# A change to a kernel

A Trainium2 kernel in Tile for eight cores. Each change is traced through the code before it is run; then its result is given, and at the end why.

## The reference

~~~python
import numpy as np
import jax
import jax.numpy as jnp
def _softmax(x, axis=-1):
    return jax.nn.softmax(x, axis=axis)
def _gelu(x):
    return jax.nn.gelu(x, approximate=True)
def _silu(x):
    return jax.nn.silu(x)
def _sigmoid(x):
    return jax.nn.sigmoid(x)
def _layernorm(x, axis=-1, eps=1e-05):
    m = jnp.mean(x, axis=axis, keepdims=True)
    v = jnp.var(x, axis=axis, keepdims=True)
    return (x - m) / jnp.sqrt(v + eps)
def _scatter_add(tgt, idx, src, axis=0):
    return tgt.at[idx].add(src)
def _segment_sum(src, seg, n):
    return jax.ops.segment_sum(src, seg, n)
kernel_name = 'mk_prb_d1_jaxref_r8_dca872'
def setup_float32(seed: int=0):
    np.random.seed(seed)
    _w = jnp.asarray
    def _L0_attn_setup():
        import jax, jax.numpy as jnp
        import numpy as np
        EMB = 128
        HEADS = 16
        HEAD_SIZE = EMB // HEADS
        B, T = (2, 256)
        key = jax.random.key(0)
        k1, k2, k3 = jax.random.split(key, 3)
        x = jax.random.normal(k1, (B, T, EMB), dtype=jnp.float32)
        w_qkv = jax.random.normal(k2, (EMB, 3 * EMB), dtype=jnp.float32) * EMB ** (-0.5)
        w_proj = jax.random.normal(k3, (EMB, EMB), dtype=jnp.float32) * EMB ** (-0.5)
        b_proj = jnp.zeros((EMB,), dtype=jnp.float32)
        return {'x': x, 'w_qkv': w_qkv, 'w_proj': w_proj, 'b_proj': b_proj}
    _L0_attn_in = _L0_attn_setup()
    def _L0_ffn_setup():
        import jax, jax.numpy as jnp
        import numpy as np
        HIDDEN = 128
        INTER = 512
        N_EXPERTS = 8
        TOP_K = 2
        INIT_STD = 0.02
        key = jax.random.key(0)
        ks = jax.random.split(key, 6)
        x = jax.random.normal(ks[0], (2, 128, HIDDEN), dtype=jnp.float32)
        Wg = jax.random.normal(ks[1], (N_EXPERTS, HIDDEN), dtype=jnp.float32) * INIT_STD
        W1 = jax.random.normal(ks[2], (N_EXPERTS, HIDDEN, INTER), dtype=jnp.float32) * INIT_STD
        b1 = jnp.zeros((N_EXPERTS, INTER), dtype=jnp.float32)
        W2 = jax.random.normal(ks[3], (N_EXPERTS, INTER, HIDDEN), dtype=jnp.float32) * INIT_STD
        b2 = jnp.zeros((N_EXPERTS, HIDDEN), dtype=jnp.float32)
        return {'x': x, 'Wg': Wg, 'W1': W1, 'b1': b1, 'W2': W2, 'b2': b2}
    _L0_ffn_in = _L0_ffn_setup()
    _d = {'L0_attn_x': _L0_attn_in['x'], 'L0_attn_w_qkv': _L0_attn_in['w_qkv'], 'L0_attn_w_proj': _L0_attn_in['w_proj'], 'L0_attn_b_proj': _L0_attn_in['b_proj'], 'L0_ffn_Wg': _L0_ffn_in['Wg'], 'L0_ffn_W1': _L0_ffn_in['W1'], 'L0_ffn_b1': _L0_ffn_in['b1'], 'L0_ffn_W2': _L0_ffn_in['W2'], 'L0_ffn_b2': _L0_ffn_in['b2']}
    _x0 = _d['L0_attn_x']
    _d['L0_attn_x'] = jax.random.normal(jax.random.fold_in(jax.random.key(0), 1), (4, 1024, 128), dtype=_x0.dtype)
    del _x0
    return _d
def reference_float32(L0_attn_x, L0_attn_w_qkv, L0_attn_w_proj, L0_attn_b_proj, L0_ffn_Wg, L0_ffn_W1, L0_ffn_b1, L0_ffn_W2, L0_ffn_b2):
    def _L0_attn_ref(x, w_qkv, w_proj, b_proj):
        import jax, jax.numpy as jnp
        import numpy as np
        EMB = 128
        HEADS = 16
        HEAD_SIZE = EMB // HEADS
        B, T = (2, 256)
        Bb, Tt, C = x.shape
        qkv = x @ w_qkv
        q, k, v = jnp.split(qkv, 3, axis=-1)
        q = q.reshape(Bb, Tt, HEADS, HEAD_SIZE).transpose(0, 2, 1, 3)
        k = k.reshape(Bb, Tt, HEADS, HEAD_SIZE).transpose(0, 2, 1, 3)
        v = v.reshape(Bb, Tt, HEADS, HEAD_SIZE).transpose(0, 2, 1, 3)
        scale = HEAD_SIZE ** (-0.5)
        wei = jnp.einsum('bhqd,bhkd->bhqk', q, k) * scale
        causal = jnp.tril(jnp.ones((Tt, Tt), dtype=bool))
        wei = jnp.where(causal, wei, -jnp.inf)
        wei = jax.nn.softmax(wei, axis=-1)
        out = jnp.einsum('bhqk,bhkd->bhqd', wei, v)
        out = out.transpose(0, 2, 1, 3).reshape(Bb, Tt, C)
        out = out @ w_proj + b_proj
        return out
    def _L0_ffn_ref(x, Wg, W1, b1, W2, b2):
        import jax, jax.numpy as jnp
        import numpy as np
        HIDDEN = 128
        INTER = 512
        N_EXPERTS = 8
        TOP_K = 2
        INIT_STD = 0.02
        orig_shape = x.shape
        xt = x.reshape(-1, HIDDEN)
        T = xt.shape[0]
        logits = xt @ Wg.T
        topk_logits, topk_idx = jax.lax.top_k(logits, TOP_K)
        w = jax.nn.softmax(topk_logits, axis=-1)
        rows = jnp.arange(T)[:, None]
        gates = jnp.zeros((T, N_EXPERTS), xt.dtype).at[rows, topk_idx].add(w)
        h = jnp.einsum('th,ehi->tei', xt, W1) + b1
        h = jax.nn.gelu(h, approximate=False)
        o = jnp.einsum('tei,eih->teh', h, W2) + b2
        y = jnp.einsum('te,teh->th', gates, o)
        return y.reshape(orig_shape)
    x = L0_attn_x
    xn = _layernorm(x, axis=-1)
    x = x + _L0_attn_ref(xn, L0_attn_w_qkv, L0_attn_w_proj, L0_attn_b_proj) + _L0_ffn_ref(xn, L0_ffn_Wg, L0_ffn_W1, L0_ffn_b1, L0_ffn_W2, L0_ffn_b2)
    return x
_drawn_inputs = setup_float32
def setup_float32(seed=0):
    import zlib
    import numpy as np
    out = dict(_drawn_inputs(seed))
    spreads = {'L0_attn_b_proj': (0.0, 0.1), 'L0_ffn_b1': (0.0, 0.483), 'L0_ffn_b2': (0.0, 0.1)}
    factors = {}
    for name, (base, spread) in spreads.items():
        noise = np.random.default_rng([zlib.crc32(name.encode()), seed]).standard_normal(out[name].shape)
        drawn = base * np.exp(spread * noise) if base else spread * noise
        out[name] = jnp.asarray(drawn.astype(out[name].dtype))
    for name, factor in factors.items():
        out[name] = (out[name] * factor).astype(out[name].dtype)
    return out
def setup_inputs():
    return {k: jnp.asarray(v).astype(jnp.bfloat16) for k, v in setup_float32(0).items()}
def reference(**inputs):
    out = reference_float32(**{k: v.astype(jnp.float32) for k, v in inputs.items()})
    return jax.tree.map(lambda v: v.astype(jnp.bfloat16), out)
~~~

## The kernel

This version passes the check below.

~~~python
import contextlib
import concourse.bass as bass
import concourse.tile as tile
from concourse import mybir
from concourse.masks import make_identity
BF = mybir.dt.bfloat16
F32 = mybir.dt.float32
I32 = mybir.dt.int32
ACTF = mybir.ActivationFunctionType
ALU = mybir.AluOpType
ET = mybir.EngineType
AX = mybir.AxisListType
PSUM = bass.MemoryType.PSUM
SCALE = 8 ** -0.5
BOUND = 70.0
CAP = 192
def input_shard_spec():
    return {"L0_attn_x": (("core_a", "core_b"), None, None)}
def kernel(tc, ins, outs):
    nc = tc.nc
    x = ins["L0_attn_x"]
    wqkv, wproj, bproj = ins["L0_attn_w_qkv"], ins["L0_attn_w_proj"], ins["L0_attn_b_proj"]
    Wg, W1, b1, W2, b2 = (ins["L0_ffn_" + k] for k in ("Wg", "W1", "b1", "W2", "b2"))
    out = outs[0]
    with contextlib.ExitStack() as st:
        cst = st.enter_context(tc.tile_pool(name="cst", bufs=1))
        pp = st.enter_context(tc.tile_pool(name="pp", bufs=4))
        sm = st.enter_context(tc.tile_pool(name="sm", bufs=2))
        psS = st.enter_context(tc.tile_pool(name="psS", bufs=2, space=PSUM))
        psA = st.enter_context(tc.tile_pool(name="psA", bufs=1, space=PSUM))
        def misc(shape, dt, name):
            return psA.tile(shape, dt, name=name, tag="misc")
        xin = cst.tile([128, 8, 128], BF, name="xin")
        xv = x[0].rearrange("(g j p) c -> g p j c", g=2, j=4)
        nc.sync.dma_start(out=xin[:, 0:2, :], in_=xv[0, :, 0:2, :])
        nc.scalar.dma_start(out=xin[:, 2:4, :], in_=xv[0, :, 2:4, :])
        wq = cst.tile([128, 384], BF, name="wq")
        nc.sync.dma_start(out=wq[:], in_=wqkv[:, :])
        nc.scalar.dma_start(out=xin[:, 4:8, :], in_=xv[1])
        wg = cst.tile([8, 128], BF, name="wg")
        nc.sync.dma_start(out=wg[:], in_=Wg[:, :])
        wp = cst.tile([128, 128], BF, name="wp")
        wpv = wproj.rearrange("(i jh r) c -> jh i r c", i=4, jh=2)
        for jh in range(2):
            nc.sync.dma_start(out=wp[64 * jh:64 * jh + 64, :], in_=wpv[jh])
        b2p = cst.tile([9, 128], BF, name="b2p")
        nc.sync.dma_start(out=b2p[0:8, :], in_=b2[:, :])
        nc.sync.dma_start(out=b2p[8:9, :], in_=bproj[:].unsqueeze(0))
        par_sp = nc.sync.partition_id() % 2
        xo = cst.tile([128, 4, 128], BF, name="xo")
        xov = x[0].rearrange("(c p two) d -> two p c d", p=128, two=2)
        nc.sync.dma_start(out=xo[:], in_=xov[bass.ds(par_sp, 1), :, :, :].squeeze(0))
        b1s = cst.tile([128, 512], BF, name="b1s")
        nc.gpsimd.memset(b1s[:].bitcast(F32), 0.0)
        nc.sync.dma_start(out=b1s[0:8, :], in_=b1[:, :])
        w1 = cst.tile([128, 8, 512], BF, name="w1")
        w2 = cst.tile([128, 8, 4, 128], BF, name="w2")
        for g in range(2):
            nc.sync.dma_start(out=w1[:, 4 * g:4 * g + 4, :], in_=W1[4 * g:4 * g + 4].rearrange("e h i -> h e i"))
            nc.sync.dma_start(out=w2[:, 4 * g:4 * g + 4], in_=W2[4 * g:4 * g + 4].rearrange("e (k p) h -> p e k h", p=128))
        regs = {}
        warm = cst.tile([128, 512], BF, name="warm")
        epst = cst.tile([128, 1], F32, name="epst")
        dmy = cst.tile([128, 1], F32, name="dmy")
        iot = cst.tile([128, 258], F32, name="iot")
        nc.gpsimd.iota(iot[:], pattern=[[1, 258]], base=0, channel_multiplier=-1, allow_small_or_imprecise_dtypes=True)
        ident = cst.tile([128, 128], BF, name="ident")
        msk = cst.tile([128, 64], BF, name="msk")
        ut = cst.tile([128, 128], BF, name="ut")
        def first():
            nc.vector.memset(warm[:], 0.0)
            regs["t"] = nc.tensor.partition_id() % 2
            wps = psA.tile([128, 512], F32, name="wps", tag="acc")
            for k in range(9):
                nc.tensor.matmul(wps[:], lhsT=warm[:, 0:128], rhs=warm[:], start=True, stop=True)
            nc.vector.memset(epst[:], 1e-5)
            nc.vector.memset(dmy[:], 0.0)
            regs["v"] = nc.vector.partition_id() % 2
            nc.vector.tensor_scalar(out=ident[:], in0=iot[:, 0:128], scalar1=0.0, scalar2=None, op0=ALU.is_equal)
            nc.vector.tensor_scalar(out=msk[:], in0=iot[:, 0:130].rearrange("p (q two) -> p two q", two=2)[:, bass.ds(regs["v"], 1), 0:64].squeeze(1),
                                    scalar1=0.0, scalar2=None, op0=ALU.is_ge)
        cm = cst.tile([128, 4, 4, 4, 8], BF, name="cm")
        nc.gpsimd.memset(cm[:].bitcast(F32), 0.0)
        for j in range(4):
            nc.gpsimd.memset(cm[:, j, :, j, :], 1.0)
        vz = cst.tile([128, 8, 8, 4, 16], BF, name="vz")
        def vz_fill(g):
            nc.gpsimd.memset(vz[:, 4 * g:4 * g + 4].bitcast(F32), 0.0)
            for kb in range(4 * g, 4 * g + 4):
                nc.gpsimd.memset(vz[:, kb, :, 1:3, 8:16], 1.0)
        wv = cst.tile([128, 8, 2, 8], BF, name="wv")
        for jl in range(2):
            nc.gpsimd.tensor_copy(out=wv[:, :, 1 - jl, :], in_=wq[:, 256:384].rearrange("c (a jl d) -> c a jl d", jl=2, d=8)[:, :, jl, :])
        vz_fill(0)
        ioe = cst.tile([128, 8], F32, name="ioe")
        nc.gpsimd.iota(ioe[:], pattern=[[1, 8]], base=0, channel_multiplier=0, allow_small_or_imprecise_dtypes=True)
        iop = cst.tile([128, 1], F32, name="iop")
        nc.gpsimd.iota(iop[:], pattern=[[1, 1]], base=0, channel_multiplier=1, allow_small_or_imprecise_dtypes=True)
        blk = cst.tile([128, 16], BF, name="blk")
        nc.gpsimd.memset(blk[:], 1.0)
        nc.gpsimd.affine_select(out=blk[:], in_=blk[:], pattern=[[-8, 16]], compare_op=ALU.is_ge, fill=0.0, base=0, channel_multiplier=1)
        nc.gpsimd.affine_select(out=blk[:], in_=blk[:], pattern=[[8, 16]], compare_op=ALU.is_ge, fill=0.0, base=7, channel_multiplier=-1)
        vz_fill(1)
        ios = cst.tile([128, CAP, 8], BF, name="ios")
        nc.gpsimd.iota(ios[:], pattern=[[1, CAP], [0, 8]], base=0, channel_multiplier=0, allow_small_or_imprecise_dtypes=True)
        ones = cst.tile([128, 128], BF, name="ones")
        nc.gpsimd.memset(ones[:], 1.0)
        iop2 = cst.tile([128, 1], F32, name="iop2")
        nc.gpsimd.iota(iop2[0:64, :], pattern=[[1, 1]], base=128, channel_multiplier=1, allow_small_or_imprecise_dtypes=True)
        nc.gpsimd.iota(iop2[64:128, :], pattern=[[1, 1]], base=128, channel_multiplier=1, allow_small_or_imprecise_dtypes=True)
        ohe = cst.tile([128, 8, CAP], BF, name="ohe")
        nc.gpsimd.memset(ohe[:], 1.0)
        nc.gpsimd.affine_select(out=ohe[:], in_=ohe[:], pattern=[[1, 8], [0, CAP]], compare_op=ALU.is_equal, fill=0.0, base=0, channel_multiplier=-1)
        wz = cst.tile([128, 4, 128], BF, name="wz")
        def make_wz():
            nc.vector.tensor_tensor(out=wz[:], in0=cm[:].rearrange("p j a b d -> p j (a b d)"),
                                    in1=wq[:, 0:128].unsqueeze(1).broadcast_to([128, 4, 128]), op=ALU.mult)
        stt = cst.tile([128, 8, 6], F32, name="stt")
        mv = cst.tile([128, 8, 2], F32, name="mv")
        rs = cst.tile([128, 8], F32, name="rs")
        nb = cst.tile([128, 8], F32, name="nb")
        xn = cst.tile([128, 8, 128], BF, name="xn")
        xnT = cst.tile([128, 2, 512], BF, name="xnT")
        kT = cst.tile([128, 1024], BF, name="kT")
        qz = cst.tile([128, 4, 512], BF, name="qz")
        MAGIC = float(0x5f3759df - 0x400000)
        def ln_stats(*js):
            for j in js:
                nc.vector.bn_stats(out=stt[:, j, :], in_=xin[:, j, :])
            for j in js:
                nc.vector.bn_aggr(out=mv[:, j, :], in_=stt[:, j, :])
        def ln_norm_first():
            sd = sm.tile([128, 4], F32, name="sd")
            nc.scalar.activation(out=sd[:], in_=mv[:, 0:4, 1], func=ACTF.Sqrt, bias=epst[:, 0:1])
            ln_stats(4)
            nc.vector.reciprocal(out=rs[:, 0:4], in_=sd[:])
            nc.vector.scalar_tensor_tensor(out=nb[:, 0:4], in0=mv[:, 0:4, 0], scalar=-1.0, in1=rs[:, 0:4], op0=ALU.mult, op1=ALU.mult)
            for j in (0, 2, 3):
                nc.vector.tensor_scalar(out=xn[:, j, :], in0=xin[:, j, :], scalar1=mv[:, j, 0:1], scalar2=rs[:, j:j + 1],
                                        op0=ALU.subtract, op1=ALU.mult)
            nc.scalar.activation(out=xn[:, 1, :], in_=xin[:, 1, :], func=ACTF.Identity, scale=rs[:, 1:2], bias=nb[:, 1:2])
            nc.scalar.activation(out=dmy[:], in_=dmy[:], func=ACTF.Exp)
        w4 = cst.tile([128, 4], F32, name="w4")
        si = cst.tile([128, 4], I32, name="si")
        y0 = cst.tile([128, 4], F32, name="y0")
        ya = cst.tile([128, 4], F32, name="ya")
        t4 = cst.tile([128, 4], F32, name="t4")
        def ln_seed():
            nc.vector.tensor_scalar(out=w4[:], in0=mv[:, 4:8, 1], scalar1=1e-5, scalar2=0.5, op0=ALU.add, op1=ALU.mult)
            nc.vector.tensor_scalar(out=si[:], in0=w4[:].bitcast(I32), scalar1=1, scalar2=None, op0=ALU.logical_shift_right)
            nc.vector.tensor_scalar(out=y0[:].bitcast(I32), in0=si[:], scalar1=-1.0, scalar2=MAGIC, op0=ALU.mult, op1=ALU.add)
        def ln_newton(it):
            y, o = (y0[:], ya[:]) if it == 0 else (ya[:], rs[:, 4:8])
            nc.vector.tensor_tensor(out=t4[:], in0=y, in1=y, op=ALU.mult)
            nc.vector.tensor_tensor(out=t4[:], in0=t4[:], in1=w4[:], op=ALU.mult)
            nc.vector.scalar_tensor_tensor(out=o, in0=t4[:], scalar=1.5, in1=y, op0=ALU.subtract, op1=ALU.mult)
        def ln_norm():
            for j in range(4, 8):
                nc.vector.tensor_scalar(out=xn[:, j, :], in0=xin[:, j, :], scalar1=mv[:, j, 0:1], scalar2=rs[:, j:j + 1],
                                        op0=ALU.subtract, op1=ALU.mult)
        def xn_transpose(g):
            tp = misc([128, 512], BF, "tp")
            for j in range(4):
                nc.tensor.transpose(tp[:, 128 * j:128 * j + 128], xn[:, 4 * g + j, :], ident[:])
            return tp
        def xn_evac(g, tp):
            nc.vector.tensor_copy(out=xnT[:, g], in_=tp[:])
        def all_cols(g):
            return xnT[:, g]
        def own_cols(g, par):
            return xnT[:, g].rearrange("c (n two) -> c two n", two=2)[:, bass.ds(par, 1)].squeeze(1)
        def qk(g):
            o = 512 * g
            pk = psS.tile([128, 3, 512], F32, name="pk", tag="S")
            nc.tensor.matmul(pk[:, 0, :], lhsT=wq[:, 128:256], rhs=all_cols(g), start=True, stop=True)
            for j in range(4):
                nc.tensor.matmul(pk[:, 1 + j // 2, 256 * (j % 2):256 * (j % 2) + 256], lhsT=wz[:, j, :], rhs=own_cols(g, regs["t"]), start=True, stop=True)
            return pk
        def qk_evac(g, pk):
            o = 512 * g
            nc.vector.tensor_copy(out=kT[:, o:o + 512], in_=pk[:, 0, :])
            for u in range(2):
                nc.scalar.copy(out=qz[:, 2 * u:2 * u + 2, 256 * g:256 * g + 256], in_=pk[:, 1 + u, :].rearrange("p (j n) -> p j n", j=2))
        def qk_late(g):
            o = 512 * g
            pk = misc([128, 512], F32, "pkl")
            nc.tensor.matmul(pk[:], lhsT=wq[:, 128:256], rhs=all_cols(g), start=True, stop=True)
            nc.vector.tensor_copy(out=kT[:, o:o + 512], in_=pk[:])
            for u in range(2):
                pk = misc([128, 2, 256], F32, "pkq")
                for j in range(2):
                    nc.tensor.matmul(pk[:, j, :], lhsT=wz[:, 2 * u + j, :], rhs=own_cols(g, regs["t"]), start=True, stop=True)
                nc.vector.tensor_copy(out=qz[:, 2 * u:2 * u + 2, 256 * g:256 * g + 256], in_=pk[:])
        def vv(g):
            o = 512 * g
            pv = misc([128, 4, 128], F32, "pv")
            for k in range(4):
                nc.tensor.matmul(pv[:, k, :], lhsT=all_cols(g)[:, 128 * k:128 * k + 128], rhs=wv[:].rearrange("c a s d -> c (a s d)"), start=True, stop=True)
            nc.vector.tensor_copy(out=vz[:, 4 * g:4 * g + 4, :, 1:3, 0:8].rearrange("p k a s d -> p (k a) s d"),
                                  in_=pv[:].rearrange("p k (a s d) -> p (k a) s d", s=2, d=8))
        xq = cst.tile([128, 512], BF, name="xq")
        gt = cst.tile([128, 4, 9], F32, name="gt")
        gT = cst.tile([9, 512], BF, name="gT")
        pm = cst.tile([128, 4, 8], BF, name="pm")
        sel = cst.tile([128, 4, 8], BF, name="sel")
        gb = cst.tile([128, 4, 9], BF, name="gb")
        cnt = cst.tile([1, 1], F32, name="cnt")
        D = [cst.tile([128, CAP, 8], BF, name="D%d" % c) for c in range(4)]
        xno = cst.tile([128, 4, 128], BF, name="xno")
        xg = cst.tile([128, 8, CAP], BF, name="xg")
        gbx = cst.tile([128, 8, 512], BF, name="gbx")
        grx = cst.tile([128, 4, 512], BF, name="grx")
        pT = cst.tile([8, 512], BF, name="pT")
        pb = cst.tile([128, 8, 512], BF, name="pb")
        pr = cst.tile([128, 4, 512], BF, name="pr")
        GT = cst.tile([128, 12, 512], BF, name="GT")
        osb = cst.tile([128, 12, 128], BF, name="osb")
        pdr = [nc.dram_tensor("slot_rows%d" % k, [8, 512], BF) for k in range(2)]
        unsafe = cst.tile([1, 1], I32, name="unsafe")
        def gating():
            for g in range(2):
                nc.vector.tensor_copy(out=xq[:, 256 * g:256 * g + 256], in_=own_cols(g, regs["v"]))
            wgT = cst.tile([128, 8], BF, name="wgT")
            tg = misc([128, 8], BF, "tg")
            nc.tensor.transpose(tg[:], wg[:], ident[0:8, 0:8])
            nc.vector.tensor_copy(out=wgT[:], in_=tg[:])
            pg = misc([128, 4, 8], F32, "pg")
            for c in range(4):
                nc.tensor.matmul(pg[:, c, :], lhsT=xq[:, 128 * c:128 * (c + 1)], rhs=wgT[:], start=True, stop=True)
            lg = cst.tile([128, 4, 8], F32, name="lg")
            nc.vector.tensor_copy(out=lg[:], in_=pg[:])
            mx = cst.tile([128, 4, 8], F32, name="mx")
            mi = cst.tile([128, 4, 8], mybir.dt.uint32, name="mi")
            for c in range(4):
                nc.vector.max(out=mx[:, c, :], in_=lg[:, c, :])
                nc.vector.max_index(out=mi[:, c, :], in_max=mx[:, c, :], in_values=lg[:, c, :])
            mif = cst.tile([128, 4, 2], F32, name="mif")
            nc.vector.tensor_copy(out=mif[:], in_=mi[:, :, 0:2])
            dl = cst.tile([128, 4], F32, name="dl")
            nc.vector.tensor_tensor(out=dl[:], in0=mx[:, :, 1], in1=mx[:, :, 0], op=ALU.subtract)
            ed = cst.tile([128, 4], F32, name="ed")
            nc.scalar.activation(out=ed[:], in_=dl[:], func=ACTF.Exp)
            wt = cst.tile([128, 4, 2], F32, name="wt")
            e1 = cst.tile([128, 4], F32, name="e1")
            nc.vector.tensor_scalar(out=e1[:], in0=ed[:], scalar1=1.0, scalar2=None, op0=ALU.add)
            nc.vector.reciprocal(out=wt[:, :, 0], in_=e1[:])
            nc.vector.tensor_tensor(out=wt[:, :, 1], in0=wt[:, :, 0], in1=ed[:], op=ALU.mult)
            nc.gpsimd.memset(gt[:], 1.0)
            oh = cst.tile([128, 2, 4, 8], F32, name="oh")
            og = cst.tile([128, 2, 4, 8], F32, name="og")
            for k in range(2):
                nc.vector.tensor_tensor(out=oh[:, k], in0=ioe[:].unsqueeze(1).broadcast_to([128, 4, 8]),
                                        in1=mif[:, :, k].unsqueeze(2).broadcast_to([128, 4, 8]), op=ALU.is_equal)
                nc.vector.tensor_tensor(out=og[:, k], in0=oh[:, k], in1=wt[:, :, k].unsqueeze(2).broadcast_to([128, 4, 8]), op=ALU.mult)
            nc.vector.tensor_tensor(out=gt[:, :, 0:8], in0=og[:, 0], in1=og[:, 1], op=ALU.add)
            nc.vector.tensor_copy(out=gb[:], in_=gt[:])
            tgt = misc([9, 512], BF, "tgt")
            for c in range(4):
                nc.tensor.transpose(tgt[:, 128 * c:128 * (c + 1)], gb[:, c, :], ident[:])
            nc.vector.tensor_copy(out=gT[:], in_=tgt[:])
            nc.vector.tensor_scalar(out=ut[:], in0=iot[:, 0:128], scalar1=0.0, scalar2=None, op0=ALU.is_ge)
            nc.vector.tensor_tensor(out=sel[:], in0=oh[:, 0], in1=oh[:, 1], op=ALU.add)
            pc = misc([128, 5, 8], F32, "pc")
            nc.tensor.matmul(pc[:, 0:4, :], lhsT=ut[:], rhs=sel[:], start=True, stop=False, skip_group_check=True)
            for c in range(4):
                nc.tensor.matmul(pc[:, c + 1:5, :], lhsT=ones[:], rhs=sel[:, c, :].unsqueeze(1).broadcast_to([128, 4 - c, 8]),
                                 start=False, stop=(c == 3), skip_group_check=True)
            pmf = cst.tile([128, 4, 8], F32, name="pmf")
            nc.vector.tensor_tensor(out=pmf[:], in0=pc[:, 0:4, :], in1=sel[:], op=ALU.mult)
            nc.vector.tensor_reduce(out=cnt[:], in_=pc[0:1, 4, :], axis=AX.X, op=ALU.max)
            nc.vector.tensor_scalar(out=pm[:], in0=pmf[:], scalar1=-1.0, scalar2=250.0, op0=ALU.add, op1=ALU.min)
        def dispatch():
            tpm = misc([8, 512], BF, "tpm")
            for c in range(4):
                nc.tensor.transpose(tpm[:, 128 * c:128 * (c + 1)], pm[:, c, :], ident[:])
            nc.vector.tensor_copy(out=pT[:], in_=tpm[:])
            for dr, src, full, half in ((pdr[0], pT[:], pb, pr), (pdr[1], gT[0:8, :], gbx, grx)):
                nc.sync.dma_start(out=dr[:, :], in_=src)
                nc.sync.dma_start(out=full[:], in_=dr[:, :].unsqueeze(0).broadcast_to([128, 8, 512]))
                prv = dr[:, :].rearrange("(u v) n -> v u n", v=2)
                for v in range(2):
                    nc.sync.dma_start(out=half[64 * v:64 * v + 64], in_=prv[v].unsqueeze(0).broadcast_to([64, 4, 512]))
            txo = misc([128, 4, 128], BF, "txo")
            for c in range(4):
                nc.tensor.transpose(txo[:, c, :], xq[:, 128 * c:128 * c + 128], ident[:])
            nc.vector.tensor_copy(out=xno[:], in_=txo[:])
            for c in range(4):
                nc.vector.tensor_tensor(out=D[c][:], in0=ios[:], in1=pm[:, c, :].unsqueeze(1).broadcast_to([128, CAP, 8]), op=ALU.is_equal)
        def dispatch_mm():
            for b in range(3):
                px = misc([128, 64, 8], F32, "px")
                for c in range(4):
                    nc.tensor.matmul(px[:], lhsT=xno[:, c, :], rhs=D[c][:, 64 * b:64 * b + 64, :], start=(c == 0), stop=(c == 3))
                nc.vector.tensor_copy(out=xg[:, :, 64 * b:64 * b + 64].rearrange("p e s -> p s e"), in_=px[:])
        def make_GT():
            nc.vector.tensor_scalar(out=GT[:, 0:8, :], in0=pb[:], scalar1=iop[:, 0:1], scalar2=None, op0=ALU.is_equal)
            nc.vector.tensor_scalar(out=GT[:, 8:12, :], in0=pr[:], scalar1=iop2[:, 0:1], scalar2=None, op0=ALU.is_equal)
        def gate_GT():
            nc.vector.tensor_tensor(out=GT[:, 0:8, :], in0=GT[:, 0:8, :], in1=gbx[:], op=ALU.mult)
            nc.vector.tensor_tensor(out=GT[:, 8:12, :], in0=GT[:, 8:12, :], in1=grx[:], op=ALU.mult)
        gel = [cst.tile([128, 4, CAP], BF, name="gel%d" % e) for e in range(8)]
        def up(e):
            ph = psS.tile([128, 3, 512], F32, name="ph", tag="S")
            for k in range(4):
                o = ph[:, k // 2, CAP * (k % 2):CAP * (k % 2) + CAP]
                nc.tensor.matmul(o, lhsT=b1s[:, 128 * k:128 * k + 128], rhs=ohe[:, e, :], start=True, stop=False)
                nc.tensor.matmul(o, lhsT=w1[:, e, 128 * k:128 * k + 128], rhs=xg[:, e, :], start=False, stop=True)
            return ph
        def gelu(e, ph):
            nc.scalar.activation(out=gel[e][:].rearrange("p (a b) s -> p a (b s)", b=2), in_=ph[:, 0:2, 0:2 * CAP], func=ACTF.Gelu)
        def down(q):
            po = misc([128, 4, 128], F32, "po")
            for a in range(4):
                t = 4 * q + a
                if t < 8:
                    for k in range(4):
                        nc.tensor.matmul(po[:, a, :], lhsT=gel[t][:, k, 0:128], rhs=w2[:, t, k, :], start=(k == 0), stop=(k == 3))
                else:
                    for v in range(2):
                        e = 2 * (t - 8) + v
                        for k in range(4):
                            nc.tensor.matmul(po[64 * v:64 * v + 64, a, :], lhsT=gel[e][:, k, 128:CAP], rhs=w2[:, e, k, :], start=(k == 0), stop=(k == 3),
                                             tile_position=(0, 64 * v))
            nc.vector.tensor_copy(out=osb[:, 4 * q:4 * q + 4, :], in_=po[:])
        def guard():
            am = cst.tile([128, 6], F32, name="am")
            qa = cst.tile([128, 512], BF, name="qa")
            kk = cst.tile([128, 1024], BF, name="kk")
            for g in range(2):
                nc.gpsimd.tensor_tensor(out=kk[:, 512 * g:512 * g + 512], in0=kT[:, 512 * g:512 * g + 512], in1=kT[:, 512 * g:512 * g + 512], op=ALU.mult)
            nc.gpsimd.tensor_tensor(out=qa[:], in0=qz[:, 0, :], in1=qz[:, 1, :], op=ALU.add)
            nc.gpsimd.tensor_tensor(out=qa[:], in0=qa[:], in1=qz[:, 2, :], op=ALU.add)
            nc.gpsimd.tensor_tensor(out=qa[:], in0=qa[:], in1=qz[:, 3, :], op=ALU.add)
            nc.gpsimd.tensor_tensor(out=qa[:], in0=qa[:], in1=qa[:], op=ALU.mult)
            for t, w in ((kk, 512), (qa, 256)):
                while w >= 64:
                    nc.vector.tensor_tensor(out=t[:, 0:w], in0=t[:, 0:w], in1=t[:, w:2 * w], op=ALU.max)
                    w //= 2
            nc.vector.tensor_reduce(out=am[:, 4:5], in_=kk[:, 0:64], axis=AX.X, op=ALU.max)
            nc.vector.tensor_reduce(out=am[:, 5:6], in_=qa[:, 0:64], axis=AX.X, op=ALU.max)
            qk1 = cst.tile([128, 1], BF, name="qk1")
            nc.vector.tensor_tensor(out=qk1[:], in0=am[:, 4:5], in1=am[:, 5:6], op=ALU.mult)
            ph = misc([1, 16], F32, "phb")
            nc.tensor.matmul(ph[:], lhsT=qk1[:], rhs=blk[:], start=True, stop=True)
            bm = cst.tile([1, 1], F32, name="bm")
            nc.vector.tensor_reduce(out=bm[:], in_=ph[:], axis=AX.X, op=ALU.max)
            ok = cst.tile([1, 2], F32, name="ok")
            nc.vector.tensor_scalar(out=ok[:, 0:1], in0=bm[:], scalar1=(BOUND / SCALE) ** 2 / 8 if BOUND > 0 else -1.0, scalar2=None, op0=ALU.is_le)
            nc.vector.tensor_scalar(out=ok[:, 1:2], in0=cnt[:], scalar1=CAP + 0.5, scalar2=None, op0=ALU.is_le)
            nc.vector.tensor_tensor(out=ok[:, 0:1], in0=ok[:, 0:1], in1=ok[:, 1:2], op=ALU.mult)
            nc.vector.tensor_scalar(out=unsafe[:], in0=ok[:, 0:1], scalar1=0.0, scalar2=None, op0=ALU.is_equal)
        SEG = [(0, 256), (256, 128), (384, 128)]
        def banks_of(sg):
            f = [([(i, j, k, 128 * k, 128) for k in range(4)], 512, None) for j in range(4) for i in range(4)]
            if sg == 0:
                return ([([(i, j, 3, 0, 64), (i, j, 1, 64, 192), (i, j, 0, 256, 256)], 512, "X") for j in range(4) for i in range(4)]
                        + [([(i, j, 2, 128 * j, 128) for j in range(4)], 512, "Y") for i in range(4)])
            if sg == 1:
                return f + [([(i, 2 * u + v, kb, 192 * v + col, w) for v in range(2) for (kb, col, w) in ((5, 0, 64), (4, 64, 128))], 384, "G")
                            for u in range(2) for i in range(4)]
            return f + [([(i, j, 7, 0, 64), (i, j, 6, 64, 128), (i, j, 4, 192, 128), (i, j, 5, 320, 128)], 448, "H") for j in range(4) for i in range(4)]
        def sets_of(sg):
            b = banks_of(sg)
            return [b[a:a + 3] for a in range(0, len(b), 3)]
        def do_S(sg, s):
            ps = psS.tile([128, 3, 512], F32, name="ps", tag="S")
            q1 = sum(SEG[sg])
            for k in range(max(len(l[0]) for l in s)):
                for b, l in enumerate(s):
                    if k < len(l[0]):
                        i, j, kb, col, n = l[0][k]
                        nc.tensor.matmul(ps[:, b, col:col + n], lhsT=kT[32 * i:32 * i + 32, 128 * kb:128 * kb + 128],
                                         rhs=qz[32 * i:32 * i + 32, j, q1 - n:q1], start=True, stop=True)
            return ps
        def runs(s):
            b = 0
            while b < len(s):
                e = b
                while e < len(s) and s[e][1:] == s[b][1:]:
                    e += 1
                yield b, e, s[b][1], s[b][2]
                b = e
        def do_exp(sg, s, ps):
            pt = pp.tile([128, 3, 512], BF, name="pt", tag="pt")
            widths = [l[1] for l in s]
            if len(set(widths)) == 1:
                nc.scalar.activation(out=pt[:, 0:len(s), 0:widths[0]], in_=ps[:, 0:len(s), 0:widths[0]], func=ACTF.Exp, scale=SCALE)
            else:
                for b, e, w, kind in runs(s):
                    nc.scalar.activation(out=pt[:, b:e, 0:w], in_=ps[:, b:e, 0:w], func=ACTF.Exp, scale=SCALE)
            for b, e, w, kind in runs(s):
                m = e - b
                if kind in ("X", "H"):
                    v = pt[:, b:e, 0:128].rearrange("p b (r q) -> p b r q", r=2)
                    nc.vector.tensor_tensor(out=v, in0=v, in1=msk[:].unsqueeze(1).unsqueeze(1).broadcast_to([128, m, 2, 64]), op=ALU.mult)
                if kind == "X":
                    v = pt[:, b:e, 256:320]
                    nc.vector.tensor_tensor(out=v, in0=v, in1=msk[:].unsqueeze(1).broadcast_to([128, m, 64]), op=ALU.mult)
                if kind == "G":
                    for r in range(2):
                        v = pt[:, b:e, 192 * r:192 * r + 128].rearrange("p b (r q) -> p b r q", r=2)
                        nc.vector.tensor_tensor(out=v, in0=v, in1=msk[:].unsqueeze(1).unsqueeze(1).broadcast_to([128, m, 2, 64]), op=ALU.mult)
                if kind == "Y":
                    v = pt[:, b:e, :].rearrange("p b (r q) -> p (b r) q", r=4)[:, :, 0:64]
                    nc.vector.tensor_tensor(out=v, in0=v, in1=msk[:].unsqueeze(1).broadcast_to([128, 4 * m, 64]), op=ALU.mult)
            return pt
        started = set()
        def do_PV(sg, s, pt, acc):
            nq = SEG[sg][1]
            for k in range(max(len(l[0]) for l in s)):
                for b, l in enumerate(s):
                    if k < len(l[0]):
                        i, j, kb, col, n = l[0][k]
                        jh, sl = j // 2, 1 - j % 2
                        first = (sg, i) not in started
                        started.add((sg, i))
                        nc.tensor.matmul(acc[32 * i:32 * i + 32, nq * jh + nq - n:nq * jh + nq],
                                         lhsT=vz[:, kb, 2 * i + jh, 2 * sl:2 * sl + 2, :].rearrange("p s w -> p (s w)"),
                                         rhs=pt[:, b, col:col + n], start=first, stop=False, skip_group_check=True, tile_position=(0, 32 * i))
        oT = [cst.tile([128, 128], BF, name="oT%d" % c) for c in range(4)]
        def attn_out(sg, acc):
            nq = SEG[sg][1]
            ncq = nq // 128
            aS = sm.tile([128, 2, 2, 128], BF, name="aS")
            av = acc[:, 0:2 * nq].rearrange("p (jh cq q) -> p jh cq q", jh=2, q=128)
            if sg == 2:
                nc.vector.tensor_copy(out=aS[:, 0, 0:ncq], in_=av[:, 0])
                nc.scalar.copy(out=aS[:, 1, 0:ncq], in_=av[:, 1])
            else:
                nc.vector.tensor_copy(out=aS[:, :, 0:ncq], in_=av)
            tq = misc([128, 32, 16], BF, "tq") if sg < 2 else psS.tile([128, 32, 16], BF, name="tq2", tag="S")
            for cq in range(ncq):
                for jh in range(2):
                    a = 2 * cq + jh
                    nc.tensor.transpose(tq[:, 8 * a:8 * a + 8, :].rearrange("q a w -> q (a w)"), aS[:, jh, cq, :], ident[:])
            n = 16 * ncq
            rec = sm.tile([128, 32], F32, name="rec")
            nc.vector.reciprocal(out=rec[:, 0:n], in_=tq[:, 0:n, 8])
            on = sm.tile([128, 32, 8], BF, name="on")
            nc.vector.tensor_tensor(out=on[:, 0:n], in0=tq[:, 0:n, 0:8], in1=rec[:, 0:n].unsqueeze(2).broadcast_to([128, n, 8]), op=ALU.mult)
            to = misc([128, 2, 128], BF, "to") if sg < 2 else psS.tile([128, 2, 128], BF, name="to2", tag="S")
            for cq in range(ncq):
                nc.tensor.transpose(to[:, cq, :], on[:, 16 * cq:16 * cq + 16, :].rearrange("q a d -> q (a d)"), ident[:])
            for cq in range(ncq):
                nc.vector.tensor_copy(out=oT[SEG[sg][0] // 128 + cq][:], in_=to[:, cq, :])
        yb = cst.tile([128, 4, 128], BF, name="yb")
        def combine_pre(c):
            py = misc([128, 128], F32, "py")
            nc.tensor.matmul(py[:], lhsT=ident[:], rhs=xo[:, c, :], start=True, stop=False)
            nc.tensor.matmul(py[:], lhsT=gT[:, 128 * c:128 * c + 128], rhs=b2p[:], start=False, stop=False)
            for t in range(12):
                nc.tensor.matmul(py[:], lhsT=GT[:, t, 128 * c:128 * c + 128], rhs=osb[:, t, :], start=False, stop=False)
            return py
        def combine_post(c, py):
            nc.tensor.matmul(py[:], lhsT=oT[c][:], rhs=wp[:], start=False, stop=True)
            nc.vector.tensor_copy(out=yb[:, c, :], in_=py[:])
        def slow():
            nmask = cst.tile([128, 1024], F32, name="nmask")
            kq = cst.tile([128, 1024], F32, name="kq")
            ysl = cst.tile([128, 4, 128], F32, name="ysl")
            sS = cst.tile([128, 1024], F32, name="sS")
            pS = cst.tile([128, 1024], BF, name="pS")
            pTs = cst.tile([128, 8, 128], BF, name="pTs")
            s4 = cst.tile([128, 4], F32, name="s4")
            qa = cst.tile([128, 512], BF, name="qas")
            qc = cst.tile([128, 128], BF, name="qc")
            qh = cst.tile([128, 128], BF, name="qh")
            osl = cst.tile([128, 128], BF, name="osl")
            oTs = cst.tile([128, 128], BF, name="oTs")
            vs = cst.tile([128, 8, 16, 8], BF, name="vs")
            bs = cst.tile([128, 16], F32, name="bs")
            gsx = cst.tile([128, 4, 512], BF, name="gsx")
            b1f = cst.tile([128, 8, 4], F32, name="b1f")
            tb = misc([128, 4, 8], BF, "tb")
            for k in range(4):
                nc.tensor.transpose(tb[:, k, :], b1s[0:8, 128 * k:128 * k + 128], ident[0:8, 0:8])
            nc.vector.tensor_copy(out=b1f[:], in_=tb[:].rearrange("p k e -> p e k"))
            for jh in range(2):
                nc.vector.tensor_copy(out=bs[:, 8 * jh:8 * jh + 8].rearrange("p (i jl) -> p i jl", jl=2),
                                      in_=blk[:].rearrange("p (i jh jl) -> p jh i jl", i=4, jh=2)[:, jh])
                for i in range(4):
                    for jl in range(2):
                        nc.vector.tensor_copy(out=vs[:, :, 8 * jh + 2 * i + jl, :], in_=vz[:, :, 2 * i + jh, 2 - jl, 0:8])
            nc.vector.tensor_tensor(out=qa[:], in0=qz[:, 0, :], in1=qz[:, 1, :], op=ALU.add)
            nc.vector.tensor_tensor(out=qa[:], in0=qa[:], in1=qz[:, 2, :], op=ALU.add)
            nc.vector.tensor_tensor(out=qa[:], in0=qa[:], in1=qz[:, 3, :], op=ALU.add)
            for a in range(4):
                nc.vector.tensor_scalar(out=kq[:, 256 * a:256 * a + 256], in0=iot[:, bass.ds(1 - regs["v"], 256)], scalar1=iop[:, 0:1], scalar2=256.0 * a - 1.0,
                                        op0=ALU.subtract, op1=ALU.add)
            nc.vector.memset(ysl[:], 0.0)
            gsl = cst.tile([128, 4, 8], F32, name="gsl")
            b1e = cst.tile([128, 4], F32, name="b1e")
            nc.vector.tensor_copy(out=gsl[:], in_=gt[:, :, 0:8])
            with tc.For_i(0, 8, 1) as e:
                nc.vector.tensor_copy(out=b1e[:], in_=b1f[:, bass.ds(e, 1), :].squeeze(1))
                w1e = w1[:, bass.ds(e, 1), :].squeeze(1)
                for hf in range(2):
                    ph = psS.tile([128, 3, 512], F32, name="phs", tag="S")
                    for q in range(2):
                        nc.tensor.matmul(ph[:, q, :], lhsT=w1e[:, 256 * hf + 128 * q:256 * hf + 128 * q + 128], rhs=xq[:], start=True, stop=True)
                        nc.scalar.activation(out=gsx[:, 2 * hf + q, :], in_=ph[:, q, :], func=ACTF.Gelu, bias=b1e[:, 2 * hf + q:2 * hf + q + 1])
                for c in range(4):
                    po = misc([128, 128], F32, "pos")
                    for ic in range(4):
                        nc.tensor.matmul(po[:], lhsT=gsx[:, ic, 128 * c:128 * c + 128], rhs=w2[:, bass.ds(e, 1), ic, :].squeeze(1), start=(ic == 0), stop=(ic == 3))
                    nc.vector.scalar_tensor_tensor(out=ysl[:, c, :], in0=po[:], scalar=gsl[:, c, bass.ds(e, 1)], in1=ysl[:, c, :], op0=ALU.mult, op1=ALU.add)
            with tc.For_i(0, 4, 1) as c:
                nc.vector.tensor_scalar(out=nmask[:], in0=kq[:], scalar1=0.0, scalar2=-1e30, op0=ALU.is_gt, op1=ALU.mult)
                nc.vector.tensor_scalar(out=kq[:], in0=kq[:], scalar1=-256.0, scalar2=None, op0=ALU.add)
                nc.vector.tensor_copy(out=qc[:], in_=qa[:, bass.ds(128 * c, 128)])
                with tc.For_i(0, 16, 1) as s:
                    nc.vector.tensor_scalar(out=qh[:], in0=qc[:], scalar1=bs[:, bass.ds(s, 1)], scalar2=None, op0=ALU.mult)
                    ps = psS.tile([128, 3, 512], F32, name="pss", tag="S")
                    for b in range(2):
                        nc.tensor.matmul(ps[:, b, :], lhsT=qh[:], rhs=kT[:, 512 * b:512 * b + 512], start=True, stop=True)
                    nc.vector.tensor_tensor(out=sS[:], in0=ps[:, 0:2, :].rearrange("p b w -> p (b w)"), in1=nmask[:], op=ALU.add)
                    nc.vector.tensor_reduce(out=s4[:, 0:1], in_=sS[:], axis=AX.X, op=ALU.max)
                    nc.vector.tensor_scalar(out=s4[:, 1:2], in0=s4[:, 0:1], scalar1=-SCALE, scalar2=None, op0=ALU.mult)
                    nc.scalar.activation(out=pS[:], in_=sS[:], func=ACTF.Exp, scale=SCALE, bias=s4[:, 1:2])
                    nc.vector.tensor_reduce(out=s4[:, 2:3], in_=pS[:], axis=AX.X, op=ALU.add)
                    nc.vector.reciprocal(out=s4[:, 3:4], in_=s4[:, 2:3])
                    tps = misc([128, 8, 128], BF, "tps")
                    for kb in range(8):
                        nc.tensor.transpose(tps[:, kb, :], pS[:, 128 * kb:128 * kb + 128], ident[:])
                    nc.vector.tensor_copy(out=pTs[:], in_=tps[:])
                    po = misc([128, 8], F32, "pos")
                    for kb in range(8):
                        nc.tensor.matmul(po[:], lhsT=pTs[:, kb, :], rhs=vs[:, kb, bass.ds(s, 1), :].squeeze(1), start=(kb == 0), stop=(kb == 7))
                    nc.vector.tensor_scalar(out=osl[:, bass.ds(8 * s, 8)], in0=po[:], scalar1=s4[:, 3:4], scalar2=None, op0=ALU.mult)
                tpo = misc([128, 128], BF, "tpo")
                nc.tensor.transpose(tpo[:], osl[:], ident[:])
                nc.vector.tensor_copy(out=oTs[:], in_=tpo[:])
                py = misc([128, 128], F32, "pys")
                nc.tensor.matmul(py[:], lhsT=ident[:], rhs=xo[:, bass.ds(c, 1), :].squeeze(1), start=True, stop=False)
                nc.tensor.matmul(py[:], lhsT=gT[:, bass.ds(128 * c, 128)], rhs=b2p[:], start=False, stop=False)
                nc.tensor.matmul(py[:], lhsT=oTs[:], rhs=wp[:], start=False, stop=True)
                yc = ysl[:, bass.ds(c, 1), :].squeeze(1)
                nc.vector.tensor_tensor(out=yc, in0=yc, in1=py[:], op=ALU.add)
            nc.vector.tensor_copy(out=xo[:], in_=ysl[:])
            nc.vector.memset(gbx[:], 0.0)
            nc.vector.memset(grx[:], 0.0)
            nc.vector.memset(gT[:], 0.0)
            nc.vector.memset(wp[:], 0.0)
            nc.vector.memset(qz[:], 0.0)
            for c in range(3):
                nc.vector.memset(oT[c][:], 0.0)
        class Attn:
            def __init__(self):
                self.todo = [(sg, s) for sg in range(3) for s in sets_of(sg)]
                self.first = [next(n for n, t in enumerate(self.todo) if t[0] == sg) for sg in range(3)]
                self.n = 0
                self.ps = None
                self.acc = None
            def run(self, upto, prefetch=True):
                while self.n < upto:
                    n, (sg, s) = self.n, self.todo[self.n]
                    ps = self.ps if self.ps is not None else do_S(sg, s)
                    self.ps = None
                    if n in self.first:
                        self.acc = psA.tile([128, 512], F32, name="acc", tag="acc")
                    pt = do_exp(sg, s, ps)
                    if n + 1 < len(self.todo) and (n + 1 < upto or prefetch):
                        self.ps = do_S(*self.todo[n + 1])
                    do_PV(sg, s, pt, self.acc)
                    if n + 1 in self.first:
                        attn_out(sg, self.acc)
                    self.n += 1
        def send(cc, every, sem, c):
            return cc.remote_dma_broadcast_einops(every[:].rearrange("p b t f -> p (b t) f"), yb[:, c, :], remote_sem=sem, repeat="R p f -> S p R f")
        def recv_store(cc, every, sem, inc, c):
            cc.wait_inc(sem, inc, acquire=[every[:]])
            nc.sync.dma_start(out=out[:, 256 * c:256 * c + 256, :].rearrange("b (p t) d -> p b (t d)", t=2),
                              in_=every[:].rearrange("p b t f -> p b (t f)"))
        at = Attn()
        total = len(at.todo)
        with tc.manual_schedule(engines={ET.DVE, ET.PE, ET.Activation}):
            first()
            ln_stats(0, 1, 2, 3)
            ln_norm_first()
            make_wz()
            tp = xn_transpose(0)
            ln_stats(5)
            xn_evac(0, tp)
            pk = qk(0)
            ln_stats(6)
            qk_evac(0, pk)
            vv(0)
            at.ps = do_S(0, at.todo[0][1])
            ln_stats(7)
            ln_seed()
        at.run(1)
        ln_newton(0)
        ln_newton(1)
        ln_norm()
        tp = xn_transpose(1)
        xn_evac(1, tp)
        at.run(2)
        qk_late(1)
        at.run(3)
        vv(1)
        gating()
        dispatch()
        at.run(5)
        guard()
        at.run(at.first[1])
        dispatch_mm()
        make_GT()
        at.run(at.first[2], prefetch=False)
        flag = nc.values_load(unsafe[0:1, 0:1], min_val=0, max_val=1)
        with tc.If(flag != 0, preferred_fallthrough_block=False):
            slow()
        for e in range(8):
            gelu(e, up(e))
        every = [cst.tile([128, 4, 2, 128], BF, name="every%d" % c) for c in range(4)]
        with tc.collective(replica_groups=[list(range(8))], shared_outs=[e[:] for e in every], sems=4) as cc:
            sems = cc.sems
            gate_GT()
            at.run(at.first[2] + 2)
            for q in range(3):
                down(q)
                at.run(at.n + 1)
            for c in range(4):
                if c == 3:
                    at.run(total - 1)
                py = combine_pre(c)
                if c == 3:
                    at.run(total)
                    attn_out(2, at.acc)
                combine_post(c, py)
                inc = send(cc, every[c], sems[c], c)
                recv_store(cc, every[c], sems[c], inc, c)
                if c < 3:
                    at.run(at.n + 1)
~~~

## The check

Each version is built for the chip and then run in the instruction-level simulator with its race detector on. The run must end, and the outputs must be finite and agree with the reference within bounds. A version can fail by a data race, a semaphore race, a deadlock, NaN or inf, wrong values, a read of memory that it has not written, or a refusal by the build. The simulator fills memory that was never written with NaN and refuses most reads of bytes that still belong to an earlier tile. Tile gives a tile its slot at its first write; tiles of one tag take their slots in the order in which the code first writes them, while other ready work may be reordered; a deadlock over slots is found when the kernel is built.

## Change 1, to the kernel above

~~~diff
--- before.py
+++ after.py
@@ -65,7 +65,7 @@
         iot = cst.tile([128, 258], F32, name="iot")
         nc.gpsimd.iota(iot[:], pattern=[[1, 258]], base=0, channel_multiplier=-1, allow_small_or_imprecise_dtypes=True)
         ident = cst.tile([128, 128], BF, name="ident")
-        msk = cst.tile([128, 64], BF, name="msk")
+        msk = cst.tile([128, 2, 64], BF, name="msk")
         ut = cst.tile([128, 128], BF, name="ut")
         def first():
             nc.vector.memset(warm[:], 0.0)
@@ -77,8 +77,9 @@
             nc.vector.memset(dmy[:], 0.0)
             regs["v"] = nc.vector.partition_id() % 2
             nc.vector.tensor_scalar(out=ident[:], in0=iot[:, 0:128], scalar1=0.0, scalar2=None, op0=ALU.is_equal)
-            nc.vector.tensor_scalar(out=msk[:], in0=iot[:, 0:130].rearrange("p (q two) -> p two q", two=2)[:, bass.ds(regs["v"], 1), 0:64].squeeze(1),
-                                    scalar1=0.0, scalar2=None, op0=ALU.is_ge)
+            for r in range(2):
+                nc.vector.tensor_scalar(out=msk[:, r, :], in0=iot[:, 0:130].rearrange("p (q two) -> p two q", two=2)[:, bass.ds(regs["v"], 1), 0:64].squeeze(1),
+                                        scalar1=0.0, scalar2=-30000.0, op0=ALU.is_lt, op1=ALU.mult)
         cm = cst.tile([128, 4, 4, 4, 8], BF, name="cm")
         nc.gpsimd.memset(cm[:].bitcast(F32), 0.0)
         for j in range(4):
@@ -362,15 +363,21 @@
         def sets_of(sg):
             b = banks_of(sg)
             return [b[a:a + 3] for a in range(0, len(b), 3)]
-        def do_S(sg, s):
+        MASKED = {"X": ((0, 2), (256, 1)), "Y": ((0, 1), (128, 1), (256, 1), (384, 1)), "G": ((0, 2), (192, 2)), "H": ((0, 2),), None: ()}
+        def do_S(sg, s, fill=0):
             ps = psS.tile([128, 3, 512], F32, name="ps", tag="S")
             q1 = sum(SEG[sg])
+            for k in range(fill):
+                nc.tensor.matmul(ps[:, 0, :], lhsT=warm[:, 0:128], rhs=warm[:], start=True, stop=True)
             for k in range(max(len(l[0]) for l in s)):
                 for b, l in enumerate(s):
                     if k < len(l[0]):
                         i, j, kb, col, n = l[0][k]
                         nc.tensor.matmul(ps[:, b, col:col + n], lhsT=kT[32 * i:32 * i + 32, 128 * kb:128 * kb + 128],
-                                         rhs=qz[32 * i:32 * i + 32, j, q1 - n:q1], start=True, stop=True)
+                                         rhs=qz[32 * i:32 * i + 32, j, q1 - n:q1], start=True, stop=True, skip_group_check=True)
+            for b, l in enumerate(s):
+                for col, r in MASKED[l[2]]:
+                    nc.tensor.matmul(ps[:, b, col:col + 64 * r], lhsT=ident[:], rhs=msk[:, 0:r, :], start=False, stop=True, skip_group_check=True)
             return ps
         def runs(s):
             b = 0
@@ -388,21 +395,6 @@
             else:
                 for b, e, w, kind in runs(s):
                     nc.scalar.activation(out=pt[:, b:e, 0:w], in_=ps[:, b:e, 0:w], func=ACTF.Exp, scale=SCALE)
-            for b, e, w, kind in runs(s):
-                m = e - b
-                if kind in ("X", "H"):
-                    v = pt[:, b:e, 0:128].rearrange("p b (r q) -> p b r q", r=2)
-                    nc.vector.tensor_tensor(out=v, in0=v, in1=msk[:].unsqueeze(1).unsqueeze(1).broadcast_to([128, m, 2, 64]), op=ALU.mult)
-                if kind == "X":
-                    v = pt[:, b:e, 256:320]
-                    nc.vector.tensor_tensor(out=v, in0=v, in1=msk[:].unsqueeze(1).broadcast_to([128, m, 64]), op=ALU.mult)
-                if kind == "G":
-                    for r in range(2):
-                        v = pt[:, b:e, 192 * r:192 * r + 128].rearrange("p b (r q) -> p b r q", r=2)
-                        nc.vector.tensor_tensor(out=v, in0=v, in1=msk[:].unsqueeze(1).unsqueeze(1).broadcast_to([128, m, 2, 64]), op=ALU.mult)
-                if kind == "Y":
-                    v = pt[:, b:e, :].rearrange("p b (r q) -> p (b r) q", r=4)[:, :, 0:64]
-                    nc.vector.tensor_tensor(out=v, in0=v, in1=msk[:].unsqueeze(1).broadcast_to([128, 4 * m, 64]), op=ALU.mult)
             return pt
         started = set()
         def do_PV(sg, s, pt, acc):
@@ -544,6 +536,8 @@
             nc.vector.memset(qz[:], 0.0)
             for c in range(3):
                 nc.vector.memset(oT[c][:], 0.0)
+        def fill_of(n, s):
+            return 2 if n < 3 else (1 if s[0][2] in (None, "H") else 0)
         class Attn:
             def __init__(self):
                 self.todo = [(sg, s) for sg in range(3) for s in sets_of(sg)]
@@ -554,13 +548,13 @@
             def run(self, upto, prefetch=True):
                 while self.n < upto:
                     n, (sg, s) = self.n, self.todo[self.n]
-                    ps = self.ps if self.ps is not None else do_S(sg, s)
+                    ps = self.ps if self.ps is not None else do_S(sg, s, fill_of(n, s))
                     self.ps = None
                     if n in self.first:
                         self.acc = psA.tile([128, 512], F32, name="acc", tag="acc")
                     pt = do_exp(sg, s, ps)
                     if n + 1 < len(self.todo) and (n + 1 < upto or prefetch):
-                        self.ps = do_S(*self.todo[n + 1])
+                        self.ps = do_S(*self.todo[n + 1], fill_of(n + 1, self.todo[n + 1][1]))
                     do_PV(sg, s, pt, self.acc)
                     if n + 1 in self.first:
                         attn_out(sg, self.acc)
~~~

### Trace

1. Hunks, in order.
   - `msk` grows from `[128, 64]` to `[128, 2, 64]` BF in pool `cst`, 128 bytes more per partition.
   - `first()`: two VectorE writes give `msk[:, r, :]` the value `(iot < 0) * -30000`, where it was 1/0 from `is_ge`.
   - `do_S`: new table `MASKED`; parameter `fill` issues warm matmuls into bank 0 of `ps`; the score matmuls gain `skip_group_check=True`; after them `ident` x `msk` matmuls with `start=False` write columns of the banks that have entries in `MASKED` (tag "S", pool `psS`).
   - `do_exp`: the four VectorE mask multiplies on `pt` go.
   - `fill_of` is added: 2, 1 or 0.
   - `Attn.run` passes `fill_of` to `do_S`.

2. Does `msk` hold the right values before its first read? Each trip writes `msk[:, r, :]` from 64 columns of `iot` at parity `regs["v"]`. Both slices r=0 and r=1 are filled, and `iot` comes from the GpSimd iota. Masked entries are -30000 rounded to bf16 (about -29952) and kept entries are zero. Since `SCALE` is 0.354, exp of about -10590 gives 0. The op pair comparison-then-mult with two immediates is the form that `slow()` uses with `is_gt, mult`. The first reader is the `do_S(0, at.todo[0][1])` in the manual block, after `first()` in program order; Tile orders that read after the write. `ident` is written in `first()` too. No other reader of `msk` remains, since the multiplies in `do_exp` were all of them. Closed.

3. Are the new matmul operands legal? `ident[:]` is [128,128] BF in SBUF, `msk[:, 0:r, :]` is [128, r, 64] BF in SBUF, and the output is fp32 PSUM of 64r columns: 64 or 128, inside one bank. The output is written as 2-D `ps[:, b, col:col + 64 * r]` while rhs is 3-D. Element counts agree: 64 to 64, or 128 to 128. Whether the builder compares dimensions as well as counts is not printed, so no finding rests on it. Contraction is 128 against 128. `warm` is memset at the head of `first()`, and the fill output `ps[:, 0, :]` has 512 columns, one bank.

4. Does a K=128 matmul after K=32 row-tile matmuls in one bank collide? Scores use `kT[32 * i:32 * i + 32, ...]`, row group i; the mask and fill use all rows. The Trainium skill warns about two TensorE writes from different row tiles of one tiling mode into one bank. A bank's list keeps one i throughout (X: fixed i; Y: fixed i, all j; G and H: fixed i), so the score matmuls of a bank share a row tile. Mixing a full-height and a short matmul in one bank already occurs in `combine_pre`: `ident` with 128 rows, then `gT` with 9 rows, then `GT` with 128, all into `py`. That shows the mix is accepted for row group 0; for i=1..3 the full-height matmul needs every row group, and the TensorE page says matmuls start and complete in program order. A collision is not established.

5. Do the mask columns cover the old multiplies? X: old 0:128 in two 64s plus 256:320; table `((0, 2), (256, 1))`. Y: starts 0, 128, 256, 384, 64 wide; four entries with r=1. G: 0:128 and 192:320; table `(0, 2), (192, 2)`. H: 0:128. Equal. None: nothing. The coverage is right.

6. Do the mask matmuls add? They carry `start=False`, so the result depends on the written-bits left by the score matmuls. Those still carry `start=True` every time. The PSUM skill page states that a first matmul clears the bits of the whole 2 KiB bank over the quadrants it writes, not just its own columns, and that a later matmul without it overwrites where the bit is clear. The score output has M=128 (`lhsT=kT[32i.., 128*kb:128*kb+128]`), so all four quadrants are cleared.

7. First trip by hand: sg 0, set 0, bank 0, i=0, j=0, kind X, list `(0,0,3,0,64), (0,0,1,64,192), (0,0,0,256,256)`, `q1=256`.
   - k=0: columns 0:64 written, their bits set.
   - k=1: `start=True` clears the bank; columns 64:256 set.
   - k=2: `start=True` clears the bank; columns 256:512 set, 0:256 clear with data kept.
   - Mask `(0, 2)`: columns 0:128, bits clear, so the scores are overwritten by 0 or -29952.
   - Mask `(256, 1)`: columns 256:320, bits set, so it adds as intended.
   
   Hence the diagonal scores of key blocks 3 and 1 are lost; a kept entry becomes exp(0) = 1. Block 0 stays right.

8. Middle trips. Y: four matmuls at 0, 128, 256, 384; only 384:512 keeps its bits, so masks at 0, 128 and 256 overwrite three heads out of four for block 2. G: matmuls at 0, 64, 192, 256; only 256:384 is set, so 0:128 and 192:256 are overwritten and 256:320 adds. Last trip, H: matmuls at 0, 64, 192, 320; the mask at 0:128 lies wholly in cleared columns, so blocks 7 and 6 lose their diagonal scores in every head.

9. Might the clear be narrower than a bank, as seen from the passing code? `do_PV` sets `start=first` once per (sg, i) and then accumulates at other columns of the same bank, e.g. first at 192:256 and later at 0:256. With `acc` reused on a bufs=1 slot, sg 1 would add onto sg 0's sums unless the single start cleared the entire bank in that quadrant. `pc` in `gating()` relies on it as well: column group 4 is first written with `start=False`. So the bank-wide rule is used by code that passes. `skip_group_check=True` only removes a group check; the semantics stay.

10. Does the fill repair it? The fill sets bits of bank 0 to the full width, but it is issued before the score matmuls, whose `start=True` clears them again. No effect on the result; the later score matmuls also overwrite the zeros in the columns that `do_exp` reads. Slots: fill is just the first write of the same `ps` tile, so tag order is unchanged, and 2 x 3 + 2 = 8 banks as before.

11. Size and kind of error. Values remain finite: kept entries give weight 1, masked ones 0, and the denominators use the same weights, so the reciprocal is of a positive sum. True scores have deviation near 1 with a heavy tail, as q and k come from normalized rows and weights of scale 128^-0.5. For a row near position 192, about 64 keys of its block get weight 1 in place of e^s. The squared deviation averages about 13, so the output moves by about sqrt(64 x 13)/(1.7 x 192), near 0.09, before projection. Rows where a diagonal score is large move by several tenths. Rows of block 0 are exact. The bound is not printed, yet this is far above bf16 rounding and touches seven blocks in eight.

12. Removed multiplies: they sat between Exp and `do_PV`; the `pt` dependency now runs from ScalarE to TensorE directly, which Tile tracks. No race follows. `guard()` reads `kT`, `qz` and `cnt`, none altered, so the slow path does not hide the error.

13. Weighing: the overwrite in step 7 happens on every schedule, because TensorE keeps matmul order. The 2-D/3-D operand pair of step 3 is only a possible build refusal, and a loose bound is the only route to a pass. The expected first failure is finite outputs that differ from the reference.

Verdict before the run: it gives wrong values (chance of passing: 7 in 100).

### Result

The version gave wrong values.

~~~text
AssertionError: relative error 2.768863e-02 > 2e-2
assert 0.027688629255410505 < 0.02
~~~

## Trying a fix

Steps 6 to 8 found it: every score matmul's `start=True` clears its bank's bits, so mask matmuls overwrite diagonal scores, giving 2.768863e-02 against the 2e-2 bound. A repair needs one clear per bank, before its first scores; `start=(k == 0)` supplies it, and the masks then add.

~~~diff
--- before.py
+++ after.py
@@ -375,5 +375,5 @@
                         i, j, kb, col, n = l[0][k]
                         nc.tensor.matmul(ps[:, b, col:col + n], lhsT=kT[32 * i:32 * i + 32, 128 * kb:128 * kb + 128],
-                                         rhs=qz[32 * i:32 * i + 32, j, q1 - n:q1], start=True, stop=True, skip_group_check=True)
+                                         rhs=qz[32 * i:32 * i + 32, j, q1 - n:q1], start=(k == 0), stop=True, skip_group_check=True)
             for b, l in enumerate(s):
                 for col, r in MASKED[l[2]]:
~~~

Each bank list has an entry at k=0, with 128 output partitions, so old bits and those of the fill are cleared once. Later scores land in disjoint, cleared columns and set their bits, so zero or about -29952 is added. The new reliance is queue order within a bank, as in `do_PV`. No space changes. Chance of passing: 91 in 100.

The patched version passed the check.

The pass confirms that one clear per bank lets the scores and the masks both survive in the simulator; the patched version was not run on a chip. It cures the fault and gives up nothing of the change: masks by matmul, the fills and `fill_of` all stay. It now relies on queue order inside a bank, as `do_PV` does with `start=first`. The printed code shows no other place to mend.

## Why change 1 failed

The rule comes from the PSUM page of the Trainium skill: a matmul with the start flag clears the written-bits of its whole 2 KiB bank in the quadrants it writes, and one without it overwrites where the bit is clear.

The base kernel also had `start=True` on every score matmul, but nothing accumulated onto those scores afterwards; its mask multiplied `pt` in SBUF.

By that page a chip would also compute wrong numbers, with no error raised; not run.

The trace in hindsight. The forecast was right. Steps 6 and 7 decided it: the bank-wide clear, worked through on the X list. Steps 8 and 9 extend it to Y, G and H and test the clear's width against `do_PV` and `pc`. Step 11's size rested on an estimate with an unprinted bound; the message now gives both. Step 3 left open whether 2-D output with 3-D rhs builds; the run reached the comparison, so it does. The row-tile doubt of step 4 was not what failed, and the patched version keeps the same mix of K=32 and K=128 matmuls; how that mix behaves on a chip was not run.

To carry over. When a mask or bias is newly accumulated onto PSUM by a `start=False` matmul, list, for each quadrant it writes, every matmul in that bank in issue order and check that every column it must add to was written by the last `start=True` matmul there before it or by a matmul between the two, since each `start=True` clears the whole bank in its quadrants and every matmul sets the bits of the columns it writes (1- or 2-byte transposes apart: they clear the bank's bits in their quadrants and set none).
